# A change to a kernel

A Trainium2 kernel in raw Bass. Each change is traced through the code before it is run; then its result is given, and at the end why.

## The inputs

From the reference program:

~~~python
kernel_name = 'mk_xattn_ffn_d1_seqx_r4_aa7a8a'
~~~

The reference program's inputs, by name, type and shape:

~~~text
x: float32 [4, 512, 512]
ctx_2048: float32 [4, 512, 512]
L0_xattn_ln_w: float32 [512]
L0_xattn_ln_b: float32 [512]
L0_xattn_wq: float32 [2048, 512]
L0_xattn_wq_scale: float32 []
L0_xattn_q_in_scale: float32 [512]
L0_xattn_wqx: float32 [2048, 512]
L0_xattn_wqx_scale: float32 []
L0_xattn_qx_in_scale: float32 [512]
L0_xattn_wk: float32 [1024, 512]
L0_xattn_wk_scale: float32 []
L0_xattn_k_in_scale: float32 [512]
L0_xattn_wv: float32 [1024, 512]
L0_xattn_wv_scale: float32 []
L0_xattn_v_in_scale: float32 [512]
L0_xattn_w_kv_x: float32 [2048, 512]
L0_xattn_qln_w: float32 [128]
L0_xattn_qln_b: float32 [128]
L0_xattn_kln_w: float32 [128]
L0_xattn_kln_b: float32 [128]
L0_xattn_qxln_w: float32 [128]
L0_xattn_qxln_b: float32 [128]
L0_xattn_kxln_w: float32 [128]
L0_xattn_kxln_b: float32 [128]
L0_xattn_wproj: float32 [512, 4096]
L0_xattn_proj_w_scale: float32 []
L0_xattn_proj_in_scale: float32 []
L0_xattn_proj_smooth: float32 [4096]
L0_ffn_wq_gate: int32 [1408, 512]
L0_ffn_s_gate: float32 [1408]
L0_ffn_wq_up: int32 [1408, 512]
L0_ffn_s_up: float32 [1408]
L0_ffn_wq_down: int32 [512, 1408]
L0_ffn_s_down: float32 [512]
~~~

## The kernel

This version passes the check below. Parts that the changes do not touch are left out, as marked.

~~~python
from contextlib import ExitStack
import numpy as np
import concourse.bass as bass
from concourse import mybir
F32 = mybir.dt.float32
BF16 = mybir.dt.bfloat16
I16 = mybir.dt.int16
I32 = mybir.dt.int32
ALU = mybir.AluOpType
ACT = mybir.ActivationFunctionType
AX_X = mybir.AxisListType.X
P = 128
B, T, DM = 4, 512, 512
NTOK = B * T
G, D = 8, 128
HPG = 2
NH = G * HPG
CH = DM // P
TT = T // P
HID = 1408
HC = HID // P
SETS = 4
GW = 8 * D
HEADS = 2 * HPG
UNITS = HEADS * TT
TILES = 2 * TT
EPS = 1e-5
FP8_MAX = 448.0
EXPONENT = 0x7F80
# ... lines 30 to 35 stand in the diff
                  ("smooth", NH * 2), ("s_gate", HC), ("s_up", HC), ("proj_in", 1), ("proj_w", 1)):
    COLS[_name] = (sum(n for _, n in COLS.values()), _n)
NCOLS = sum(n for _, n in COLS.values())
def block_kernel(nc, x, ctx_t, w_group, w_proj, w_gate, w_up, w_down, cols, s_down, out):
    x_tiles = x.rearrange("(b t p) d -> b p t d", b=B, p=P)
    out_tiles = out.rearrange("(b t p) d -> b t p d", b=B, p=P)
    ctx_chunks = ctx_t.rearrange("(c p) t -> c p t", p=P)
    wg_chunks = w_group.rearrange("g (c p) n -> g c p n", p=P)
    heads_dram = nc.dram_tensor("quantised_heads", (B, G, P, HEADS * T), BF16, kind="Internal").ap()
    stack = ExitStack()
    with stack:
        def sb(name, shape, dt):
            return stack.enter_context(nc.sbuf_tensor(name, shape, dt))
        def psum(name):
            return stack.enter_context(nc.psum_tensor(name, [P, 512], F32))
        def sem(name):
# ... lines 52 to 61 stand in the diff
        pscale = sb("pscale", [P, 1], F32)
        centre = sb("centre", [P, 8], F32)
        minus_half = sb("minus_half", [P, 8], F32)
        stats = sb("stats", [P, TT, 6], F32)
        moments = sb("moments", [P, TT, 2], F32)
        spread = sb("spread", [P, TT], F32)
        rstd = sb("rstd", [P, TT], F32)
        w_sum = sb("w_sum", [P, 8], F32)
        w_mean = sb("w_mean", [P, 8], F32)
        neg_max = sb("neg_max", [P, 4], F32)
        p_sum = sb("p_sum", [P, 4], F32)
# ... lines 73 to 90 left out
        def c_(name, i=0, n=1):
            at = COLS[name][0] + i
            return col[:, at:at + n]
        carve = Carve(wide)
        xq = carve([SETS, CH, NTOK], BF16)
        ctx_hi = carve([CH, NTOK], BF16)
        ctx_lo = carve([CH, NTOK], BF16)
        PART, PAR = CH * GW, 2 * CH * GW
        w_bf = carve([2 * PAR], BF16)
        carve = Carve(wide)
        wp = carve([G * HEADS, DM], BF16)
        wgu = carve([CH, 2 * HID], BF16)
        wd = carve([HC, DM], BF16)
        stage = carve([2, 4096], F32)
        h_hi = carve([HC, T], BF16)
        h_lo = carve([HC, T], BF16)
        zt_hi = carve([CH, T], BF16)
        zt_lo = carve([CH, T], BF16)
        carve = Carve(stage.rearrange("p a b -> p (a b)").bitcast(BF16))
        silu = carve([2, T], F32)
        hid = carve([2, T], F32)
        scaled = carve([2, DM], F32)
        carve = Carve(local)
# ... lines 114 to 124 stand in the diff
        v_hi = carve([2, 2, TT, D], BF16)
        v_lo = carve([2, 2, TT, D], BF16)
        pt_hi = carve([2, TT, T], BF16)
        pt_lo = carve([2, TT, T], BF16)
        heads = carve([HEADS, T], BF16)
        y = carve([2, T], BF16)
        mag = carve([T], BF16)
        summed = carve([T], BF16)
# ... lines 133 to 136 left out
        p_norm = carve([2, T], F32)
        carve = Carve(local)
        heads_in = carve([G, HEADS, T], BF16)
        x1 = carve([2 * TT * DM], F32)
        x_res = carve([TT, DM], F32)
        z3 = carve([TT, DM], F32)
        y_out = carve([2, DM], F32)
        sdown = carve([DM], F32)
        ps_s = [psum(f"ps_s{i}") for i in range(2)]
        ps_pt = [psum(f"ps_pt{i}") for i in range(2)]
        ps_pj = [psum(f"ps_pj{i}") for i in range(2)]
# ... lines 148 to 153 stand in the diff
        ident_zero = sem("ident_zero")
        ones_set = sem("ones_set")
        const_ready = sem("const_ready")
        scales_ready = sem("scales_ready")
        x_loaded = sem("x_loaded")
        ctx_loaded = sem("ctx_loaded")
        ctx_hi_done = sem("ctx_hi_done")
        ctx_lo_done = sem("ctx_lo_done")
        ln_step = sem("ln_step")
        ln_var = sem("ln_var")
# ... lines 164 to 170 stand in the diff
        w_loaded = sem("w_loaded")
        w_step = sem("w_step")
        w_centred = sem("w_centred")
        w_scaled = sem("w_scaled")
        w_hi_done = sem("w_hi_done")
        w_ready = sem("w_ready")
# ... lines 177 to 179 left out
        vlo_done = sem("vlo_done")
# ... lines 181 to 194 left out
        ptlo_done = sem("ptlo_done")
        pv_done = sem("pv_done")
        y_done = sem("y_done")
        heads_done = sem("heads_done")
        heads_stored = sem("heads_stored")
# ... lines 200 to 218 left out
        out_stored = [sem(f"out_stored{i}") for i in range(2)]
        LN_STEPS = 2 * TT
        QUANT_STEPS = 4
        N_STAGE, PROJ_PIECES, GATE_UP_PIECES = 10, 4, 4
        SLOTS = B * UNITS
# ... lines 224 to 231 stand in the diff
        STAGE_SLOTS = [SLOTS - UNITS + 2 + 3 * n for n in range(PROJ_PIECES)]
        CONVERT_LAG = 6
        def slots(last):
            return range(SLOTS + (TAIL if last else 0))
        def unit_at(slot, lag, first):
            u = slot - lag
            return [u] if u < SLOTS and (u >= 0 or not first) else []
        def head_at(slot, lag, first):
            u = slot - lag - (TT - 1)
            return [u // TT] if u % TT == 0 and u < SLOTS and (u >= 0 or not first) else []
        def tile_at(slot, lag, first, last):
            k, odd = divmod(slot - lag - 1, 2)
            n = GROUP_TILES - TILES if last else GROUP_TILES
            return [k] if not odd and k < n and (k >= 0 or not first) else []
        def prep_at(slot, lag, last):
            return [c for c in range(CH) if PREP_FIRST + PREP_STEP * c + lag == slot and not last]
        def tile_place(k):
            return (k // TILES + 1) % 2, k % TILES
        def stage_pieces(wp_d, wg_d, wu_d, wd_d):
# ... lines 251 to 254 left out
            for k, src in enumerate((wg_d, wu_d)):
                v = src.rearrange("(c p) n -> p c n", p=P)
# ... lines 257 to 260 left out
            pieces.append((v[:, 6:HC], wd[:, 6:HC], -128.0))
            return pieces
# ... lines 263 to 278 stand in the diff
                src, dst, _ = pieces[n]
                if n >= 2:
                    sp.wait_ge(stage_done, n - 1)
                rows, width = src.shape[1], src.shape[2]
                view = stage[:, n % 2, 0:rows * width].bitcast(src.dtype)
                sp.dma_start(view.rearrange("p (r w) -> p r w", w=width), src).then_inc(stage_loaded[n % 2], 16)
            pieces = stage_pieces(w_proj, w_gate, w_up, w_down)
# ... lines 286 to 294 stand in the diff
                            dst = heads_dram[H // HEADS % B, bass.ds(g + H // GROUP_HEADS, 1)]
                            sp.dma_start(dst.rearrange("o p n -> (o p) n"), heads.rearrange("p h t -> p (h t)"))\
                                .then_inc(heads_stored, 16)
                    if last and slot in STAGE_SLOTS:
                        if slot == STAGE_SLOTS[0]:
                            sp.wait_ge(proj_done, GROUP_TILES * G)
                        stage_load(STAGE_SLOTS.index(slot))
            group(0, True, False)
            with sp.Fori(1, G - 1) as g:
                group(g, False, False)
            group(G - 1, False, True)
            sp.wait_ge(heads_done, B * HEADS * G)
            sp.dma_start(sdown[:], s_down).then_inc(sdown_in, 16)
            sp.wait_ge(heads_stored, 16 * (B * G + FREE))
            sp.dma_start(heads_in.rearrange("p g h t -> p g (h t)"),
                         heads_dram[0].rearrange("g p n -> p g n")).then_inc(heads_back, 16)
            sp.dma_start(x_res[:], x_tiles[0]).then_inc(x_back, 16)
            for n in range(PROJ_PIECES, N_STAGE):
                stage_load(n)
            def store(b, tt):
                sp.wait_ge(out_ready, TT * b + tt + 1)
                dst = out_tiles[b, tt] if isinstance(b, int) else out_tiles[bass.ds(b, 1), tt].rearrange("o p d -> (o p) d")
                sp.dma_start(dst, y_out[:, tt % 2]).then_inc(out_stored[tt % 2], 16)
            with sp.Fori(1, B) as b:
                sp.wait_ge(pj_done, TT * b)
                sp.dma_start(heads_in.rearrange("p g h t -> p g (h t)"),
                             heads_dram[bass.ds(b, 1)].rearrange("o g p n -> p (o g) n")).then_inc(heads_back, 16)
                sp.wait_ge(x1_done, TT * b)
                sp.dma_start(x_res[:], x_tiles[bass.ds(b, 1)].rearrange("o p t d -> (o p) t d")).then_inc(x_back, 16)
                for tt in range(TT):
                    store(b - 1, tt)
            for tt in range(TT):
                store(B - 1, tt)
            for stored in out_stored:
                sp.wait_ge(stored, 16 * (B * TT // 2 + FREE))
# ... lines 330 to 349 stand in the diff
                dst = ps_pj[i % 2]
                if half == 0 and not (isinstance(t, int) and t < 2):
                    pe.wait_ge(qn_done, t - 1)
                cross = i >= TT
                jobs = []
                if not cross:
                    jobs.append((0, 256, [(xq[:, 0, c, tok], c, part) for c in range(CH) for part in range(2)]))
                    jobs.append((256, 128, [(xq[:, 2, c, tok], c, part) for c in range(CH) for part in range(2)]))
                    jobs.append((384, 128, [(xq[:, 3, c, tok], c, part) for c in range(CH) for part in range(2)]))
                else:
                    jobs.append((0, 256, [(xq[:, 1, c, tok], c, part) for c in range(CH) for part in range(2)]))
                    jobs.append((256, 256, [(ctx_hi[:, c, tok], c, part) for c in range(CH) for part in range(2)] +
                                           [(ctx_lo[:, c, tok], c, 0) for c in range(CH)]))
                for at, n, terms in (jobs[:1] if half == 0 else jobs[1:]):
                    for k, (lhs, c, part) in enumerate(terms):
                        last = mm(dst[:, at:at + n], lhs, w_at(par, part, c, cross * 512 + at, n),
# ... lines 366 to 368 left out
            def turn_qk(i, t):
                pe.wait_ge(qn_done, t + 1)
                pe.wait_ge(full_done, t)
# ... lines 372 to 378 stand in the diff
                for half in range(2):
                    project(0, i, half, 0, i)
                if i >= 1:
                    turn_qk(i - 1, i - 1)
            turn_qk(TILES - 1, TILES - 1)
            def group(g, first, last):
                for slot in slots(last):
                    for u in unit_at(slot, 0, first):
                        b, head, qt = u // UNITS, u // TT % HEADS, u % TT
                        cross, hh = head // HPG, head % HPG
                        if u % (UNITS // 2) == 0:
                            pe.wait_ge(qklo_done, TILES * (B * g + b) + TT * (1 + cross))
                        if not first or u >= 2:
                            pe.wait_ge(exp_done, SLOTS * g + u - 1)
                        qs = slice(qt * P, (qt + 1) * P)
                        q_h, q_l = qk_hi[:, b % 2, cross, hh, qs], qk_lo[:, b % 2, cross, hh, qs]
                        k_h, k_l = qk_hi[:, b % 2, cross, 2], qk_lo[:, b % 2, cross, 2]
# ... lines 396 to 401 stand in the diff
                            pe.wait_ge(ptlo_done, SLOTS * g + u - 1)
                        for tc in range(TT):
                            last_tr = tr(ps_pt[u % 2][:, tc * P:(tc + 1) * P], p_norm[:, u % 2, tc * P:(tc + 1) * P],
                                         ident[:])
# ... lines 406 to 430 stand in the diff
                group(g, False, False)
            group(G - 1, False, True)
            def out_projection(b):
                pe.wait_ge(heads_back, 16 * (b + 1))
                for tt in range(TT):
                    if tt >= 2:
                        pe.wait_ge(x1_done, TT * b + tt - 1)
                    for f in range(G * HEADS):
                        last = mm(ps_s[tt % 2][:], heads_in[:, f // HEADS, f % HEADS, tt * P:(tt + 1) * P], wp[:, f],
# ... lines 440 to 446 stand in the diff
                    for c in range(CH):
                        last = tr(ps_pt[tt % 2][:, c * P:(c + 1) * P], z3[:, tt, c * P:(c + 1) * P], ident[:])
# ... lines 449 to 477 left out
            with pe.Fori(1, B) as b:
# ... lines 479 to 482 left out
            down(B - 1, False)
        @block.scalar
        def _(act):
            a = nc.scalar.activation
            act.sem_inc(y_done, FREE)
# ... lines 488 to 508 stand in the diff
                a(sq[:], ps_pj[i % 2][:, 0:3 * D], ACT.Square).then_inc(sq_done, 1)
            def v_part(b, i, t):
                a(v_hi[:, b % 2, i // TT, i % TT], ps_pj[i % 2][:, 3 * D:4 * D], ACT.Copy).then_inc(vhi_done, 1)
            def qk_part(b, i, t):
                act.wait_ge(qt_done, t + 1)
                act.wait_ge(qklo_done, t)
                cross, ts = i // TT, slice((i % TT) * P, (i % TT + 1) * P)
                w, bias = qscaled[:, 2 * cross:2 * cross + 1], qscaled[:, 2 * cross + 1:2 * cross + 2]
                kw, kb = ("kxln_w", "kxln_b") if cross else ("kln_w", "kln_b")
# ... lines 518 to 521 left out
                a(qk_full[:, 2 * D:3 * D], k_in, ACT.Identity, bias=c_(kb), scale=c_(kw)).then_inc(full_done, 1)
            act.wait_ge(xq_done, B * CH)
# ... lines 524 to 529 left out
            def convert(n):
                src, dst, offset = stage_pieces(w_proj, w_gate, w_up, w_down)[n]
                act.wait_ge(stage_loaded[n % 2], 16 * (n // 2 + 1))
                rows, width = src.shape[1], src.shape[2]
                raw = stage[:, n % 2, 0:rows * width].bitcast(src.dtype).rearrange("p (r w) -> p r w", w=width)
                a(dst, raw, ACT.Copy, bias=offset).then_inc(stage_done, 1)
            def group(g, first, last):
                for slot in slots(last):
                    for u in unit_at(slot, EXP_LAG, first):
                        act.wait_ge(max_done, SLOTS * g + u + 1)
                        if not first or u >= 2:
                            act.wait_ge(norm_done, SLOTS * g + u - 1)
                        a(p_exp[:, u % 2], ps_s[u % 2][:], ACT.Exp, bias=neg_max[:, u % 4:u % 4 + 1],
                          accum_out=p_sum[:, u % 4:u % 4 + 1]).then_inc(exp_done, 1)
                    for k in tile_at(slot, SQ_LAG, first, last):
                        b, i = tile_place(k)
                        t = GROUP_TILES * g + TILES + k
                        squares(i, t)
# ... lines 548 to 553 stand in the diff
                        if qt == 0 and (not first or H >= 2):
                            act.wait_ge(pv_done, GROUP_HEADS * g + H - 1)
                        a(pt_hi[:, H % 2, :, qt * P:(qt + 1) * P], ps_pt[u % 2].rearrange("p (c t) -> p c t", c=TT),
# ... lines 557 to 569 stand in the diff
            with act.Fori(1, G - 1) as g:
                group(g, False, False)
# ... lines 572 to 574 left out
            def finish(b):
                for tt in range(TT):
                    act.wait_ge(z3t_done, TT * b + tt + 1)
                    a(zt_hi[:, :, tt * P:(tt + 1) * P], ps_pt[tt % 2].rearrange("p (c t) -> p c t", c=CH), ACT.Copy)\
                        .then_inc(zthi_done, 1)
                def h_part(m):
                    act.wait_ge(hid_done, HC * b + m + 1)
                    a(h_hi[:, m], hid[:, m % 2], ACT.Copy).then_inc(hhi_done, 1)
                for m in range(HC):
# ... lines 584 to 586 left out
                    a(silu[:, m % 2], ps_pj[m % 2][:], ACT.Silu, scale=c_("s_gate", m)).then_inc(silu_done, 1)
# ... lines 588 to 590 left out
            with act.Fori(0, B) as b:
                finish(b)
        @block.gpsimd
        def _(pool):
# ... lines 595 to 597 left out
                                    pattern=[[-1, P]], channel_multiplier=1).then_inc(const_ready, 1)
            nc.gpsimd.memset(minus_half[:], -0.5).then_inc(const_ready, 1)
# ... lines 600 to 622 stand in the diff
            def qk_rest(b, i, t):
                pool.wait_ge(full_done, t + 1)
                cross, ts = i // TT, slice((i % TT) * P, (i % TT + 1) * P)
                tt_(qk_lo[:, b % 2, cross, :, ts], qk_full[:].rearrange("p (h t) -> p h t", h=3),
                    qk_hi[:, b % 2, cross, :, ts], ALU.subtract).then_inc(qklo_done, 1)
            for i in range(TILES):
# ... lines 629 to 631 left out
            qk_rest(0, TILES - 1, TILES - 1)
            def group(g, first, last):
                for slot in slots(last):
                    for k in tile_at(slot, REST_LAG, first, last):
                        qk_rest(*tile_place(k), GROUP_TILES * g + TILES + k)
                    for u in unit_at(slot, EXP_LAG, first):
                        pool.wait_ge(rsum_done, SLOTS * g + u + 1)
                        if not first or u >= 2:
                            pool.wait_ge(pt_done, SLOTS * g + u - 1)
                        tt_(p_norm[:, u % 2], p_exp[:, u % 2], r_sum[:, u % 4:u % 4 + 1].to_broadcast([P, T]), ALU.mult)\
                            .then_inc(norm_done, 1)
# ... lines 643 to 649 stand in the diff
            with pool.Fori(1, G - 1) as g:
                group(g, False, False)
            group(G - 1, False, True)
            with pool.Fori(0, B) as b:
                power(2 * B + b)
                for m in range(HC):
                    pool.wait_ge(hhi_done, HC * b + m + 1)
                    tt_(h_lo[:, m], hid[:, m % 2], h_hi[:, m], ALU.subtract).then_inc(hlo_done, 1)
# ... lines 658 to 669 stand in the diff
                v.tensor_scalar(qscaled[:, k:k + 1], c_(name), float(D) ** -0.5, None, ALU.mult)
# ... lines 671 to 705 stand in the diff
                dve.wait_ge(quant_step, at + 1)
                v.tensor_scalar(magnitude.bitcast(I16), val.bitcast(I16), EXPONENT, None, ALU.bitwise_and)\
                    .then_inc(quant_step, 1)
                dve.wait_ge(quant_step, at + 2)
                v.tensor_scalar(magnitude, magnitude, MIN_BINADE, KEEP4, ALU.max, ALU.mult).then_inc(quant_step, 1)
                dve.wait_ge(quant_step, at + 3)
                v.tensor_tensor(total, val, magnitude, ALU.add).then_inc(quant_step, 1)
                dve.wait_ge(quant_step, at + 4)
                if free:
                    free()
                shape = dst.shape
                if len(shape) == 3:
# ... lines 718 to 749 stand in the diff
                    .then_inc(red_done, 1)
                dve.wait_ge(red_done, t + 1)
                v.tensor_scalar(head_var[:, i % 2, 0:3], sq_sum[:, i % 2, 0:3], 1.0 / D, EPS, ALU.mult, ALU.add)\
                    .then_inc(var_done, 1)
            def v_rest(b, i, t):
                dve.wait_ge(vhi_done, t + 1)
                v.tensor_tensor(v_lo[:, b % 2, i // TT, i % TT], ps_pj[i % 2][:, 3 * D:4 * D],
                                v_hi[:, b % 2, i // TT, i % TT], ALU.subtract).then_inc(vlo_done, 1)
            def head_norm(i, t):
                dve.wait_ge(rstd_done, t + 1)
                if not isinstance(t, int) or t >= 2:
                    dve.wait_ge(qt_done, t - 1)
                v.tensor_tensor(qn[:, i % 2].rearrange("p (h d) -> p h d", h=3),
                                ps_pj[i % 2][:, 0:3 * D].rearrange("p (h d) -> p h d", h=3),
                                head_rstd[:, i % 2, 0:3].unsqueeze(2).to_broadcast([P, 3, D]), ALU.mult)\
                    .then_inc(qn_done, 1)
            for i in range(TILES):
                head_variance(i, i)
                v_rest(0, i, i)
# ... lines 769 to 774 stand in the diff
                        dst = slice(qt * P, (qt + 1) * P)
                        v.tensor_tensor(pt_lo[:, H % 2, :, dst], ps_pt[u % 2].rearrange("p (c t) -> p c t", c=TT),
                                        pt_hi[:, H % 2, :, dst], ALU.subtract).then_inc(ptlo_done, 1)
                    for u in unit_at(slot, 0, first):
                        dve.wait_ge(s_done, SLOTS * g + u + 1)
                        v.tensor_reduce(neg_max[:, u % 4:u % 4 + 1], ps_s[u % 2][:], AX_X, ALU.max, negate=True)\
                            .then_inc(max_done, 1)
# ... lines 782 to 797 stand in the diff
                        def stored():
# ... lines 799 to 804 stand in the diff
            group(G - 1, False, True)
            def x1_at(b, tt):
                if isinstance(b, int):
                    at = (b % 2) * TT * DM + tt * DM
                    return x1[:, at:at + DM]
                return x1[:, bass.ds((b % 2) * (TT * DM) + tt * DM, DM)]
            def residual(b):
# ... lines 812 to 817 left out
                dve.sem_inc(waited_dve, 1)
                layer_norm(2 * B + b, lambda tt: x1_at(b, tt), z3)
            def output(b):
                for tt in range(TT):
                    dve.wait_ge(down_done, TT * b + tt + 1)
                    v.tensor_tensor(scaled[:, tt % 2], ps_s[tt % 2][:], sdown[:], ALU.mult).then_inc(scaled_done, 1)
                    dve.wait_ge(scaled_done, TT * b + tt + 1)
                    dve.wait_ge(out_stored[tt % 2], 16 * (TT // 2 * b + tt // 2 + FREE))
                    v.tensor_tensor(y_out[:, tt % 2], scaled[:, tt % 2], x1_at(b, tt), ALU.add).then_inc(out_ready, 1)
            def hidden(b):
                for tt in range(TT):
                    dve.wait_ge(zthi_done, TT * b + tt + 1)
                    dst = slice(tt * P, (tt + 1) * P)
                    v.tensor_tensor(zt_lo[:, :, dst], ps_pt[tt % 2].rearrange("p (c t) -> p c t", c=CH), zt_hi[:, :, dst],
                                    ALU.subtract).then_inc(ztlo_done, 1)
                for m in range(HC):
# ... lines 834 to 837 left out
                    v.scalar_tensor_tensor(hid[:, m % 2], ps_up[m % 2][:], c_("s_up", m), silu[:, m % 2],
                                           ALU.mult, ALU.mult).then_inc(hid_done, 1)
# ... lines 840 to 847 left out
def kernel(**inputs):
# ... lines 849 to 861 left out
    def column(v):
# ... lines 863 to 891 left out
~~~

## The check

Each version is built for the chip and then run in the instruction-level simulator with its race detector on. The run must end, and the outputs must be finite and agree with the reference within bounds. A version can fail by a data race, a semaphore race, a deadlock, NaN or inf, wrong values, a read of memory that it has not written, or a refusal by the build. The simulator fills memory that was never written with NaN and refuses most reads of bytes that still belong to an earlier tile.

## Change 1, to the kernel above

~~~diff
--- before.py
+++ after.py
@@ -30,6 +30,8 @@
 MIN_BINADE = 2.0 ** -6
 KEEP4 = 24.0
 FREE = 1
+W_FREE = 2
+Z_FREE = 2 * 2
 COLS = {}
 for _name, _n in (("ln_w", CH), ("ln_b", CH), ("in_scale", SETS * CH), ("w_scale", SETS), ("qln_w", 1), ("qln_b", 1),
                   ("qxln_w", 1), ("qxln_b", 1), ("kln_w", 1), ("kln_b", 1), ("kxln_w", 1), ("kxln_b", 1),
@@ -52,10 +54,9 @@
             return stack.enter_context(nc.semaphore(name))
         wide = sb("wide", [P, 65536], BF16)
         local = sb("local", [P, 35840], BF16)
-        w_raw = sb("w_raw", [P, GW], F32)
+        w_raw = sb("w_raw", [P, 2 * GW], F32)
         ident = sb("ident", [P, P], F32)
         col = sb("col", [P, NCOLS], F32)
-        rscale = sb("rscale", [P, SETS * CH], F32)
         wscale = sb("wscale", [P, CH * 8], F32)
         rsmooth = sb("rsmooth", [P, NH * 2], F32)
         qscaled = sb("qscaled", [P, 4], F32)
@@ -114,11 +115,13 @@
         x_in = carve([2, TT, DM], F32)
         z1 = carve([TT, DM], F32)
         z2 = carve([TT, DM], F32)
-        ln_t = carve([2, T], F32)
         y4 = carve([2, SETS * T], BF16)
         mag4 = carve([SETS * T], BF16)
         sum4 = carve([SETS * T], BF16)
         ctx_raw = carve([NTOK], F32)
+        rscale = carve([SETS * CH], F32)
+        ln_scale = carve([SETS * CH], F32)
+        ln_bias = carve([SETS * CH], F32)
         carve = Carve(local)
         qk_hi = carve([2, 2, 3, T], BF16)
         qk_lo = carve([2, 2, 3, T], BF16)
@@ -148,6 +151,8 @@
         ps_qt = psum("ps_qt")
         ps_o = psum("ps_o")
         ps_up = [ps_qt, ps_o]
+        def raw(c):
+            return w_raw[:, bass.ds((c % 2) * GW, GW)]
         waited_act = sem("waited_act")
         waited_dve = sem("waited_dve")
         cols_in = sem("cols_in")
@@ -164,7 +169,6 @@
         ln_rstd = sem("ln_rstd")
         ln_z = sem("ln_z")
         zt_done = sem("zt_done")
-        lnt_done = sem("lnt_done")
         y4_done = sem("y4_done")
         quant_step = sem("quant_step")
         xq_done = sem("xq_done")
@@ -224,8 +228,8 @@
         GROUP_TILES = B * TILES
         GROUP_HEADS = B * HEADS
         EXP_LAG, TURN_LAG, SPLIT_LAG = 1, 3, 4
-        PV_LAG, Y_LAG, QUANT_LAG, STORE_LAG = 5, 6, 7, 8
-        SQ_LAG, VAR_LAG, QN_LAG, QT_LAG, QK_LAG, REST_LAG = 1, 2, 3, 4, 5, 6
+        PV_LAG, Y_LAG, QUANT_LAG, STORE_LAG = 5, 8, 9, 10
+        SQ_LAG, VAR_LAG, QN_LAG, QT_LAG, QK_LAG, REST_LAG = 1, 1, 2, 3, 4, 5
         PREP_FIRST, PREP_STEP = 4, 10
         CENTRE_LAG, SCALE_LAG, HI_LAG, LO_LAG = 1, 3, 5, 6
         TAIL = 4 + STORE_LAG
@@ -263,16 +267,18 @@
         block = stack.enter_context(nc.Block())
         @block.sync
         def _(sp):
-            for first in (x_loaded, heads_stored, *out_stored):
+            for first in (x_loaded, w_loaded, heads_stored, *out_stored):
                 sp.sem_inc(first, 16 * FREE)
             sp.dma_start(col[:], cols).then_inc(cols_in, 16)
             with sp.Fori(0, B) as b:
                 sp.wait_ge(x_loaded, 16 * (b + FREE))
+                sp.wait_ge(ln_z, 2 * b - 3 + Z_FREE)
                 x_dst = local[:, bass.ds((b % 2) * (2 * TT * DM), 2 * TT * DM)].bitcast(F32)
                 sp.dma_start(x_dst.rearrange("p (t d) -> p t d", t=TT),
                              x_tiles[bass.ds(b, 1)].rearrange("o p t d -> (o p) t d")).then_inc(x_loaded, 16)
-                sp.wait_ge(w_ready, b + FREE)
-                sp.dma_start(w_raw[:], wg_chunks[0, bass.ds(b, 1)].rearrange("o p n -> (o p) n")).then_inc(w_loaded, 16)
+                sp.wait_ge(w_loaded, 16 * (b + FREE))
+                sp.wait_ge(w_ready, b - 1 + W_FREE)
+                sp.dma_start(raw(b), wg_chunks[0, bass.ds(b, 1)].rearrange("o p n -> (o p) n")).then_inc(w_loaded, 16)
                 sp.wait_ge(ctx_lo_done, b + FREE)
                 sp.dma_start(ctx_raw[:], ctx_chunks[bass.ds(b, 1)].rearrange("o p t -> (o p) t")).then_inc(ctx_loaded, 16)
             def stage_load(n):
@@ -286,9 +292,10 @@
             def group(g, first, last):
                 for slot in slots(last):
                     for c in prep_at(slot, -PREP_FIRST, last):
-                        sp.wait_ge(w_ready, CH * g + CH + c + FREE)
+                        sp.wait_ge(w_loaded, 16 * (CH * g + CH + c + FREE))
+                        sp.wait_ge(w_ready, CH * g + CH + c - 1 + W_FREE)
                         src = wg_chunks[bass.ds(g + 1, 1), c].rearrange("o p n -> (o p) n")
-                        sp.dma_start(w_raw[:], src).then_inc(w_loaded, 16)
+                        sp.dma_start(raw(c), src).then_inc(w_loaded, 16)
                     for H in head_at(slot, STORE_LAG, first):
                         if H % HEADS == HEADS - 1:
                             sp.wait_ge(heads_done, GROUP_HEADS * g + H + 1)
@@ -330,20 +337,18 @@
         @block.tensor
         def _(pe):
             mm, tr = nc.tensor.matmul, nc.tensor.transpose
-            pe.sem_inc(zt_done, FREE)
             pe.wait_ge(const_ready, 1)
             with pe.Fori(0, B) as b:
-                pe.wait_ge(ln_z, 2 * b + 2)
+                pe.wait_ge(ln_z, 2 * b + 2 + Z_FREE)
                 for c in range(CH):
                     if c >= 2:
-                        pe.wait_ge(lnt_done, CH * b + c - 1)
+                        pe.wait_ge(y4_done, CH * b + c - 1)
                     for tt in range(TT):
                         last = tr(ps_pt[c % 2][:, tt * P:(tt + 1) * P], z2[:, tt, c * P:(c + 1) * P], ident[:])
                     last.then_inc(zt_done, 1)
             def w_at(par, part, c, at, n):
                 start = part * PART + c * GW + at
-                return w_bf[:, bass.ds(par * PAR + start, n)] if not isinstance(par, int) else \
-                    w_bf[:, par * PAR + start:par * PAR + start + n]
+                return w_bf[:, bass.ds(par * PAR, PAR)][:, start:start + n]
             def project(b, i, half, par, t):
                 c0 = i % TT
                 tok = slice(b * T + c0 * P, b * T + (c0 + 1) * P)
@@ -372,7 +377,7 @@
                 for h in range(3):
                     last = tr(ps_qt[:, h * D:(h + 1) * D], qn[:, i % 2, h * D:(h + 1) * D], ident[:])
                 last.then_inc(qt_done, 1)
-            pe.wait_ge(w_ready, CH + FREE)
+            pe.wait_ge(w_ready, CH + W_FREE)
             pe.wait_ge(xq_done, B * CH)
             pe.wait_ge(ctx_lo_done, CH + FREE)
             for i in range(TILES):
@@ -396,6 +401,20 @@
                         mm(ps_s[u % 2][:], q_h, k_h, start=True, stop=False)
                         mm(ps_s[u % 2][:], q_h, k_l, start=False, stop=False)
                         mm(ps_s[u % 2][:], q_l, k_h, start=False, stop=True).then_inc(s_done, 1)
+                    for u in unit_at(slot, PV_LAG + TT - 1, first):
+                        H, tc = u // TT, u % TT
+                        b, head = H // HEADS, H % HEADS
+                        cross = head // HPG
+                        if tc == 0:
+                            pe.wait_ge(ptlo_done, SLOTS * g + TT * (H + 1))
+                            pe.wait_ge(y_done, GROUP_HEADS * g + H + FREE)
+                        vh, vl = v_hi[:, b % 2, cross, tc], v_lo[:, b % 2, cross, tc]
+                        ph, pl = pt_hi[:, H % 2, tc], pt_lo[:, H % 2, tc]
+                        mm(ps_o[:], vh, ph, start=(tc == 0), stop=False)
+                        mm(ps_o[:], vh, pl, start=False, stop=False)
+                        last_mm = mm(ps_o[:], vl, ph, start=False, stop=(tc == TT - 1))
+                        if tc == TT - 1:
+                            last_mm.then_inc(pv_done, 1)
                     for u in unit_at(slot, TURN_LAG, first):
                         pe.wait_ge(norm_done, SLOTS * g + u + 1)
                         if not first or u >= 2:
@@ -406,25 +425,11 @@
                         last_tr.then_inc(pt_done, 1)
                     for k in tile_at(slot, QT_LAG, first, last):
                         turn_qk(tile_place(k)[1], GROUP_TILES * g + TILES + k)
-                    for H in head_at(slot, PV_LAG, first):
-                        b, head = H // HEADS, H % HEADS
-                        cross = head // HPG
-                        pe.wait_ge(ptlo_done, SLOTS * g + TT * (H + 1))
-                        pe.wait_ge(y_done, GROUP_HEADS * g + H + FREE)
-                        if head % HPG == 0:
-                            pe.wait_ge(vlo_done, TILES * (B * g + b) + TT * (1 + cross))
-                        for tc in range(TT):
-                            vh, vl = v_hi[:, b % 2, cross, tc], v_lo[:, b % 2, cross, tc]
-                            ph, pl = pt_hi[:, H % 2, tc], pt_lo[:, H % 2, tc]
-                            mm(ps_o[:], vh, ph, start=(tc == 0), stop=False)
-                            mm(ps_o[:], vh, pl, start=False, stop=False)
-                            last_mm = mm(ps_o[:], vl, ph, start=False, stop=(tc == TT - 1))
-                        last_mm.then_inc(pv_done, 1)
                     k, half = slot // 2, slot % 2
                     if k < (GROUP_TILES - TILES if last else GROUP_TILES):
                         b, i = k // TILES, k % TILES
                         if k == GROUP_TILES - TILES and half == 0:
-                            pe.wait_ge(w_ready, CH * g + 2 * CH + FREE)
+                            pe.wait_ge(w_ready, CH * g + 2 * CH + W_FREE)
                         project((b + 1) % B, i, half, (g + 1) % 2 if b == B - 1 else g % 2, GROUP_TILES * g + TILES + k)
             group(0, True, False)
             with pe.Fori(1, G - 1) as g:
@@ -440,7 +445,7 @@
                                   start=(f == 0), stop=(f == G * HEADS - 1))
                     last.then_inc(pj_done, 1)
             def turn_z(b):
-                pe.wait_ge(ln_z, 2 * B + b + 1)
+                pe.wait_ge(ln_z, 2 * B + b + 1 + Z_FREE)
                 for tt in range(TT):
                     if tt >= 2:
                         pe.wait_ge(ztlo_done, TT * b + tt - 1)
@@ -488,21 +493,25 @@
             def weight_hi(par, c, count):
                 act.wait_ge(w_scaled, count)
                 act.sem_inc(waited_act, 1)
-                a(w_bf[:, bass.ds(par * PAR + c * GW, GW)], w_raw[:], ACT.Copy).then_inc(w_hi_done, 1)
+                a(w_bf[:, bass.ds(par * PAR + c * GW, GW)], raw(c), ACT.Copy).then_inc(w_hi_done, 1)
             act.wait_ge(scales_ready, 1)
             with act.Fori(0, B) as b:
                 for c in range(CH):
-                    act.wait_ge(lnt_done, CH * b + c + 1)
+                    act.wait_ge(zt_done, CH * b + c + 1)
                     if c >= 2:
                         act.wait_ge(xq_done, CH * b + c - 1)
                     for s in range(SETS):
-                        last = a(y4[:, c % 2, s * T:(s + 1) * T], ln_t[:, c % 2], ACT.Copy,
-                                 scale=rscale[:, s * CH + c:s * CH + c + 1])
+                        k = s * CH + c
+                        last = a(y4[:, c % 2, s * T:(s + 1) * T], ps_pt[c % 2][:], ACT.Identity,
+                                 scale=ln_scale[:, k:k + 1], bias=ln_bias[:, k:k + 1])
                     last.then_inc(y4_done, 1)
-                weight_hi(0, b, b + 1)
-                act.wait_ge(ctx_loaded, 16 * (b + 1))
-                act.sem_inc(waited_act, 1)
-                a(ctx_hi[:, bass.ds(b, 1)].rearrange("p o t -> p (o t)"), ctx_raw[:], ACT.Copy).then_inc(ctx_hi_done, 1)
+                    if c == 1:
+                        act.wait_ge(ctx_loaded, 16 * (b + 1))
+                        act.sem_inc(waited_act, 1)
+                        a(ctx_hi[:, bass.ds(b, 1)].rearrange("p o t -> p (o t)"), ctx_raw[:], ACT.Copy)\
+                            .then_inc(ctx_hi_done, 1)
+                    if c == 2:
+                        weight_hi(0, b, b + 1)
             def squares(i, t):
                 act.wait_ge(proj_done, t + 1)
                 act.wait_ge(red_done, t)
@@ -548,6 +557,13 @@
                         v_part(b, i, t)
                     for k in tile_at(slot, QK_LAG, first, last):
                         qk_part(*tile_place(k), GROUP_TILES * g + TILES + k)
+                    for H in head_at(slot, Y_LAG, first):
+                        act.wait_ge(pv_done, GROUP_HEADS * g + H + 1)
+                        if not first or H >= 2:
+                            act.wait_ge(heads_done, GROUP_HEADS * g + H - 1)
+                        act.sem_inc(waited_act, 1)
+                        column = HEADS * (g + H // GROUP_HEADS) + H % HEADS
+                        a(y[:, H % 2], ps_o[:], ACT.Copy, scale=rsmooth[:, bass.ds(column, 1)]).then_inc(y_done, 1)
                     for u in unit_at(slot, TURN_LAG, first):
                         H, qt = u // TT, u % TT
                         act.wait_ge(pt_done, SLOTS * g + u + 1)
@@ -557,13 +573,6 @@
                           ACT.Copy).then_inc(pthi_done, 1)
                     for c in prep_at(slot, HI_LAG, last):
                         weight_hi((g + 1) % 2, c, CH * g + CH + c + 1)
-                    for H in head_at(slot, Y_LAG, first):
-                        act.wait_ge(pv_done, GROUP_HEADS * g + H + 1)
-                        if not first or H >= 2:
-                            act.wait_ge(heads_done, GROUP_HEADS * g + H - 1)
-                        act.sem_inc(waited_act, 1)
-                        column = HEADS * (g + H // GROUP_HEADS) + H % HEADS
-                        a(y[:, H % 2], ps_o[:], ACT.Copy, scale=rsmooth[:, bass.ds(column, 1)]).then_inc(y_done, 1)
                     if last and slot - CONVERT_LAG in STAGE_SLOTS:
                         convert(STAGE_SLOTS.index(slot - CONVERT_LAG))
             group(0, True, False)
@@ -600,23 +609,38 @@
             tt_ = nc.gpsimd.tensor_tensor
             def spread_cols(v):
                 return v.unsqueeze(2).to_broadcast([P, 8, D])
-            w3 = w_raw[:].rearrange("p (k d) -> p k d", k=8)
-            def weight_centre(count):
+            def by_head(c):
+                return raw(c).rearrange("p (k d) -> p k d", k=8)
+            def weight_centre(c, count):
                 pool.wait_ge(w_step, 2 * count)
-                tt_(w3, w3, spread_cols(w_mean[:]), ALU.subtract).then_inc(w_centred, 1)
+                tt_(by_head(c), by_head(c), spread_cols(w_mean[:]), ALU.subtract).then_inc(w_centred, 1)
             def weight_scale(c, count):
                 pool.wait_ge(w_centred, count)
-                tt_(w3, w3, spread_cols(wscale[:, bass.ds(8 * c, 8)]), ALU.mult).then_inc(w_scaled, 1)
+                tt_(by_head(c), by_head(c), spread_cols(wscale[:, bass.ds(8 * c, 8)]), ALU.mult).then_inc(w_scaled, 1)
             def power(n):
                 pool.wait_ge(ln_var, n + 1)
                 tt_(rstd[:], spread[:], minus_half[:, 0:TT], ALU.pow).then_inc(ln_rstd, 1)
             pool.wait_ge(const_ready, 2)
             pool.wait_ge(scales_ready, 1)
-            with pool.Fori(0, B) as b:
-                power(2 * b)
-                power(2 * b + 1)
-                weight_centre(b + 1)
+            power(0)
+            power(1)
+            def prepare_weights(b):
+                weight_centre(b, b + 1)
                 weight_scale(b, b + 1)
+            def rests(b):
+                pool.wait_ge(w_hi_done, b + 1)
+                tt_(w_bf[:, bass.ds(b * GW + PART, GW)], raw(b), w_bf[:, bass.ds(b * GW, GW)], ALU.subtract)\
+                    .then_inc(w_ready, 1)
+                pool.wait_ge(ctx_hi_done, b + 1)
+                tt_(ctx_lo[:, bass.ds(b, 1)].rearrange("p o t -> p (o t)"), ctx_raw[:],
+                    ctx_hi[:, bass.ds(b, 1)].rearrange("p o t -> p (o t)"), ALU.subtract).then_inc(ctx_lo_done, 1)
+            with pool.Fori(0, B - 1) as b:
+                power(2 * b + 2)
+                prepare_weights(b)
+                power(2 * b + 3)
+                rests(b)
+            prepare_weights(B - 1)
+            rests(B - 1)
             def head_power(i, t):
                 pool.wait_ge(var_done, t + 1)
                 tt_(head_rstd[:, i % 2, 0:3], head_var[:, i % 2, 0:3], minus_half[:, 0:3], ALU.pow).then_inc(rstd_done, 1)
@@ -643,7 +667,7 @@
                     for k in tile_at(slot, VAR_LAG, first, last):
                         head_power(tile_place(k)[1], GROUP_TILES * g + TILES + k)
                     for c in prep_at(slot, CENTRE_LAG, last):
-                        weight_centre(CH * g + CH + c + 1)
+                        weight_centre(c, CH * g + CH + c + 1)
                     for c in prep_at(slot, SCALE_LAG, last):
                         weight_scale(c, CH * g + CH + c + 1)
             group(0, True, False)
@@ -658,12 +682,13 @@
         @block.vector
         def _(dve):
             v = nc.vector
-            dve.sem_inc(w_ready, FREE)
+            dve.sem_inc(w_ready, W_FREE)
+            dve.sem_inc(ln_z, Z_FREE)
             dve.sem_inc(ctx_lo_done, FREE)
             v.memset(centre[:], 1.0 / D).then_inc(ones_set, 1)
             dve.wait_ge(ones_set, 1)
             dve.wait_ge(cols_in, 16)
-            v.reciprocal(rscale[:], c_("in_scale", 0, SETS * CH))
+            v.reciprocal(rscale, c_("in_scale", 0, SETS * CH)).then_inc(ones_set, 1)
             v.reciprocal(rsmooth[:], c_("smooth", 0, NH * 2))
             v.tensor_tensor(pscale[:], c_("proj_in"), c_("proj_w"), ALU.mult)
             for k, name in enumerate(("qln_w", "qln_b", "qxln_w", "qxln_b")):
@@ -671,35 +696,46 @@
             v.memset(centre[:, 3:4], 0.0)
             v.memset(centre[:, 7:8], 0.0)
             v.memset(wscale[:], 1.0).then_inc(ones_set, 1)
-            dve.wait_ge(ones_set, 2)
+            dve.wait_ge(ones_set, 3)
+            for s in range(SETS):
+                sets = slice(s * CH, (s + 1) * CH)
+                v.tensor_tensor(ln_scale[:, sets], c_("ln_w", 0, CH), rscale[:, sets], ALU.mult)
+                v.tensor_tensor(ln_bias[:, sets], c_("ln_b", 0, CH), rscale[:, sets], ALU.mult)
             for k, s in ((0, 0), (1, 0), (2, 2), (3, 3), (4, 1), (5, 1)):
-                last = v.tensor_scalar(wscale[:].rearrange("p (c k) -> p c k", k=8)[:, :, k], c_("in_scale", s * CH, CH), c_("w_scale", s), None, ALU.mult)
+                last = v.tensor_scalar(wscale[:].rearrange("p (c k) -> p c k", k=8)[:, :, k], c_("in_scale", s * CH, CH),
+                                       c_("w_scale", s), None, ALU.mult)
             last.then_inc(scales_ready, 1)
             dve.wait_ge(scales_ready, 1)
-            def weight_sums(count):
-                dve.wait_ge(w_loaded, 16 * count)
-                v.tensor_reduce(w_sum[:], w_raw[:].rearrange("p (k d) -> p k d", k=8), AX_X, ALU.add).then_inc(w_step, 1)
+            def weight_sums(c, count):
+                dve.wait_ge(w_loaded, 16 * (count + FREE))
+                v.tensor_reduce(w_sum[:], raw(c).rearrange("p (k d) -> p k d", k=8), AX_X, ALU.add).then_inc(w_step, 1)
                 dve.wait_ge(w_step, 2 * count - 1)
                 v.tensor_tensor(w_mean[:], w_sum[:], centre[:], ALU.mult).then_inc(w_step, 1)
             def weight_lo(par, c, count):
                 dve.wait_ge(w_hi_done, count)
                 hi = w_bf[:, bass.ds(par * PAR + c * GW, GW)]
                 lo = w_bf[:, bass.ds(par * PAR + c * GW + PART, GW)]
-                v.tensor_tensor(lo, w_raw[:], hi, ALU.subtract).then_inc(w_ready, 1)
-            def layer_norm(n, src, dst):
+                v.tensor_tensor(lo, raw(c), hi, ALU.subtract).then_inc(w_ready, 1)
+            def ln_stats(src):
                 for tt in range(TT):
                     v.bn_stats(stats[:, tt], src(tt)).then_inc(ln_step, 1)
+            def ln_variance(n):
                 dve.wait_ge(ln_step, LN_STEPS * n + TT)
                 dve.sem_inc(waited_dve, 1)
                 for tt in range(TT):
                     v.bn_aggr(moments[:, tt], stats[:, tt]).then_inc(ln_step, 1)
                 dve.wait_ge(ln_step, LN_STEPS * (n + 1))
                 v.tensor_scalar(spread[:], moments[:, :, 1], EPS, None, ALU.add).then_inc(ln_var, 1)
+            def ln_apply(n, src, dst):
                 dve.wait_ge(ln_rstd, n + 1)
                 for tt in range(TT):
                     last = v.tensor_scalar(dst[:, tt], src(tt), moments[:, tt, 0:1], rstd[:, tt:tt + 1],
                                            ALU.subtract, ALU.mult)
                 last.then_inc(ln_z, 1)
+            def layer_norm(n, src, dst):
+                ln_stats(src)
+                ln_variance(n)
+                ln_apply(n, src, dst)
             def quantise(n, dst, val, magnitude, total, signal, free=None):
                 at = QUANT_STEPS * n
                 v.tensor_scalar(val, val, FP8_MAX, -FP8_MAX, ALU.min, ALU.max).then_inc(quant_step, 1)
@@ -718,32 +754,39 @@
                     total = total.rearrange("p (s t) -> p s t", t=shape[2])
                     magnitude = magnitude.rearrange("p (s t) -> p s t", t=shape[2])
                 v.tensor_tensor(dst, total, magnitude, ALU.subtract).then_inc(signal, 1)
-            with dve.Fori(0, B) as b:
-                dve.wait_ge(x_loaded, 16 * (b + 1 + FREE))
+            def x_at(b):
+                xb = local[:, bass.ds((b % 2) * (2 * TT * DM), 2 * TT * DM)].bitcast(F32)
+                return lambda tt: xb[:, tt * DM:(tt + 1) * DM]
+            def z1_at(tt):
+                return z1[:, tt]
+            def quantise_chunk(b, c):
+                dve.wait_ge(y4_done, CH * b + c + 1)
+                quantise(CH * b + c, xq[:, :, c, bass.ds(b * T, T)], y4[:, c % 2], mag4, sum4, xq_done)
+            dve.wait_ge(x_loaded, 16 * (1 + FREE))
+            layer_norm(0, x_at(0), z1)
+            dve.wait_ge(ln_z, 1 + Z_FREE)
+            layer_norm(1, z1_at, z2)
+            with dve.Fori(0, B - 1) as b:
+                weight_sums(b, b + 1)
+                n = 2 * b + 2
+                dve.wait_ge(x_loaded, 16 * (b + 2 + FREE))
                 dve.sem_inc(waited_dve, 1)
-                xb = local[:, bass.ds((b % 2) * (2 * TT * DM), 2 * TT * DM)].bitcast(F32)
-                layer_norm(2 * b, lambda tt: xb[:, tt * DM:(tt + 1) * DM], z1)
-                dve.wait_ge(ln_z, 2 * b + 1)
-                dve.wait_ge(zt_done, CH * b + FREE)
+                ln_stats(x_at(b + 1))
+                quantise_chunk(b, 0)
+                ln_variance(n)
+                quantise_chunk(b, 1)
+                ln_apply(n, x_at(b + 1), z1)
+                dve.wait_ge(ln_z, n + 1 + Z_FREE)
                 dve.sem_inc(waited_dve, 1)
-                layer_norm(2 * b + 1, lambda tt: z1[:, tt], z2)
-                def quantise_chunk(c):
-                    dve.wait_ge(y4_done, CH * b + c + 1)
-                    quantise(CH * b + c, xq[:, :, c, bass.ds(b * T, T)], y4[:, c % 2], mag4, sum4, xq_done)
-                for c in range(CH):
-                    dve.wait_ge(zt_done, CH * b + c + 1 + FREE)
-                    if c >= 2:
-                        dve.wait_ge(y4_done, CH * b + c - 1)
-                    v.tensor_scalar(ln_t[:, c % 2], ps_pt[c % 2][:], c_("ln_w", c), c_("ln_b", c), ALU.mult, ALU.add)\
-                        .then_inc(lnt_done, 1)
-                    if c >= 1:
-                        quantise_chunk(c - 1)
-                quantise_chunk(CH - 1)
-                weight_sums(b + 1)
-                weight_lo(0, b, b + 1)
-                dve.wait_ge(ctx_hi_done, b + 1)
-                v.tensor_tensor(ctx_lo[:, bass.ds(b, 1)].rearrange("p o t -> p (o t)"), ctx_raw[:],
-                                ctx_hi[:, bass.ds(b, 1)].rearrange("p o t -> p (o t)"), ALU.subtract).then_inc(ctx_lo_done, 1)
+                ln_stats(z1_at)
+                quantise_chunk(b, 2)
+                ln_variance(n + 1)
+                quantise_chunk(b, 3)
+                dve.wait_ge(zt_done, CH * (b + 1))
+                ln_apply(n + 1, z1_at, z2)
+            weight_sums(B - 1, B)
+            for c in range(CH):
+                quantise_chunk(B - 1, c)
             def head_variance(i, t):
                 dve.wait_ge(sq_done, t + 1)
                 v.tensor_reduce(sq_sum[:, i % 2, 0:3], sq[:].rearrange("p (h d) -> p h d", h=3), AX_X, ALU.add)\
@@ -769,6 +812,10 @@
                 head_norm(i, i)
             def group(g, first, last):
                 for slot in slots(last):
+                    for k in tile_at(slot, QN_LAG, first, last):
+                        b, i = tile_place(k)
+                        v_rest(b, i, GROUP_TILES * g + TILES + k)
+                        head_norm(i, GROUP_TILES * g + TILES + k)
                     for u in unit_at(slot, SPLIT_LAG, first):
                         H, qt = u // TT, u % TT
                         dve.wait_ge(pthi_done, SLOTS * g + u + 1)
@@ -782,16 +829,6 @@
                     for u in unit_at(slot, EXP_LAG, first):
                         dve.wait_ge(exp_done, SLOTS * g + u + 1)
                         v.reciprocal(r_sum[:, u % 4:u % 4 + 1], p_sum[:, u % 4:u % 4 + 1]).then_inc(rsum_done, 1)
-                    for k in tile_at(slot, QN_LAG, first, last):
-                        head_norm(tile_place(k)[1], GROUP_TILES * g + TILES + k)
-                    for k in tile_at(slot, VAR_LAG, first, last):
-                        b, i = tile_place(k)
-                        head_variance(i, GROUP_TILES * g + TILES + k)
-                        v_rest(b, i, GROUP_TILES * g + TILES + k)
-                    for c in prep_at(slot, 0, last):
-                        weight_sums(CH * g + CH + c + 1)
-                    for c in prep_at(slot, LO_LAG, last):
-                        weight_lo((g + 1) % 2, c, CH * g + CH + c + 1)
                     for H in head_at(slot, QUANT_LAG, first):
                         head = H % HEADS
                         dve.wait_ge(y_done, GROUP_HEADS * g + H + 1 + FREE)
@@ -799,6 +836,12 @@
                             if head == 0:
                                 dve.wait_ge(heads_stored, 16 * (B * g + H // HEADS + FREE))
                         quantise(B * CH + GROUP_HEADS * g + H, heads[:, head], y[:, H % 2], mag, summed, heads_done, stored)
+                    for c in prep_at(slot, 0, last):
+                        weight_sums(c, CH * g + CH + c + 1)
+                    for c in prep_at(slot, LO_LAG, last):
+                        weight_lo((g + 1) % 2, c, CH * g + CH + c + 1)
+                    for k in tile_at(slot, VAR_LAG, first, last):
+                        head_variance(tile_place(k)[1], GROUP_TILES * g + TILES + k)
             group(0, True, False)
             with dve.Fori(1, G - 1) as g:
                 group(g, False, False)
~~~

### Trace

1. Hunks in order.
- Constants: `W_FREE = 2`, `Z_FREE = 4`.
- `w_raw` doubles; `rscale` leaves its own tensor.
- Carve: `ln_t` goes; `rscale`, `ln_scale`, `ln_bias` enter `local`.
- `raw(c)` selects a half of `w_raw`; `lnt_done` goes.
- Lags: Y/QUANT/STORE are 8/9/10; VAR, QN, QT, QK, REST each drop by one.
- SP: initial `w_loaded`; waits on `ln_z`, `w_loaded`, `w_ready`.
- PE: transposes wait on `y4_done`; `w_at` slices twice; PV is spread over four slots, without its `vlo_done` wait.
- ACT: `y4` straight from `ps_pt`; ctx and weight highs move inside the chunk loop; y moves before `pt_hi`.
- Pool: takes the prologue low parts.
- DVE: pipelined layer norm; `v_rest` moves beside `head_norm`; group order changes.

2. Space in bytes per partition. `wide` 131072, `local` 71680, `w_raw` 8192: 210944. `ident` 512, `col` 92 columns = 368, `wscale` 128, `rsmooth` 128, `qscaled` 16, `pscale` 4, `centre` and `minus_half` 64, `stats` 96, `moments` 32, `spread` and `rstd` 32, `w_sum` and `w_mean` 64, `neg_max` and `p_sum` 32: 212420. The Trainium skill's SBUF page gives about 208 KiB usable, so about 400 remain. The later carve of `local` prints 57344 plus `p_norm` 4096; the 10240 left over equal two `p_exp` slots, `sq`, two `qn` slots and `qk_full`, so those likely sit in the four unseen carve lines. The small head statistics need little more than 100. The total is tight and not fully printed, but it appears to fit. The first carve ends at 57344 + 192, inside `local`.

3. Constants. `ones_set` receives centre 1, `rscale` 1, `wscale` 1; `dve.wait_ge(ones_set, 3)` precedes the reads of `rscale`. `ln_scale[:, sets]` at s*CH+c is ln_w[c]*rscale[s*CH+c], and ACT reads k = s*CH+c. (z*w+b)*r equals z*(w*r)+(b*r), so values shift only by rounding. ACT reads after `scales_ready`, whose increment follows on the same DVE queue.

4. Weight buffers. Load n waits `w_ready >= n+1`, with 2 given at the start. n=0 and 1 pass at once; n=2 needs 3, chunk 0 finished; n=3 needs 4; n=4 (group 0, c=0) needs 5, chunk 2, the same half. Group chunk 4(g+1)+c has the parity of c, so `raw(c)` agrees. DVE waits 16*(count+1), matching the initial 16. PE needs 4+2.

5. Could `weight_sums(1)` overwrite `w_mean` while Pool centres chunk 0? The previous guard, single buffering, is gone. DVE passes `ln_apply(3)` first, needing `ln_rstd` 4 from `power(3)`; Pool issues that after `weight_scale(0)`, which waited on `w_centred`. The read is over. For n=4, DVE has been through `head_norm`, whose `rstd_done` comes after `rests(3)` on Pool.

6. x buffers. SP waits `ln_z >= 2b+1`: b=0 and 1 are satisfied by the free 4; b=2 needs 5, LN 0 applied, the last reader of x(0); b=3 needs 7, LN 2, reader of x(1). PE waits 2b+6: two norms at b=0, eight at b=3. `turn_z` carries `Z_FREE` too.

7. `ps_pt` and `y4` across batches. Within a batch PE c=2 waits `y4_done >= 4b+1`. Chunks 0 and 1 of b+1 have no such wait. They wait on `ln_z` of LN 2b+3, which DVE issues after `quantise_chunk(b, 3)` waited `y4_done >= 4b+4`; that proves ACT's reads finished and puts the `y4` consumers ahead on DVE. `z2` is protected by `zt_done >= CH*(b+1)`, and `zt_done` no longer has a free count.

8. Does the prologue stall? b=0: ACT does chunks 0 and 1, ctx high, chunk 2, then weight high. Weight high needs Pool scale(0), after `power(2)`, which needs `ln_variance(2)`, issued before quantise chunk 1. Chunk 2's `y4_done` precedes weight high, so DVE reaches `ln_variance(3)` and frees `power(3)`; `rests(0)` then lets SP load ctx 1 and x 2. x(1) was issued before SP stopped on ctx 1. Trip b=2 needs x(3), which needs `ctx_lo_done >= 3` from `rests(1)`, already free of DVE's trip 2. After the loop `weight_sums(3)` feeds `prepare_weights(3)`. No cycle appears.

9. Layer norm state. `ln_step` moves 8 per norm and `ln_variance(n)` waits 8n+4, then 8n+8. DVE rewrites `spread` only after `ln_rstd` for the previous norm. Pool rewrites `rstd` after the next `ln_var`, queued behind the previous apply. The quantise calls keep n at 0 to 15 in order. The first two `bn_stats` lack the `waited_dve` increment that other sites have; their waits are constants and the ordering holds without it.

10. PV. Unit u = 4H+tc is issued at slot u+8, so head H runs at 4H+8 to 4H+11. ACT y at 4H+11, DVE quantise 4H+12, SP store 4H+13. The final store is SLOTS+9, under TAIL 14. At a group's slot 0, u=-8 gives H=-2, head 2, batch parity 1: correct. `ps_o` restarts only after `y_done` of H-1; banks do not mix with the interleaved work. `pt_hi[H%2]` at 4H+3 waits for PV of H-2, which PE issues at 4H+3 before its turn.

11. The dropped `vlo_done`. PV waits `ptlo_done` for unit 4H+3, issued by DVE at slot 4H+7. `v_lo` for batch b cross 0 ends at slot 16b-7 and cross 1 at 16b+1, earlier on the same DVE queue; the PSUM page calls that queue strict FIFO, so the later increment covers them. `v_hi` is covered because `v_rest` waited on `vhi_done`.

12. Overwrites of v by batch b+2: ACT `v_part` at 16b+18 for cross 0, PV's last read at 16b+15; cross 1 at 16b+26 against 16b+23. `proj_done` is raised by PE after those PV matmuls, so this is ordered by semaphore as well as by slot.

13. Tile chain: squares 2k+2, variance at the end of DVE slot 2k+2, power on Pool 2k+2, norm 2k+3, turn 2k+4, qk 2k+5, rest 2k+6. DVE waits on no Pool result between its reciprocal and variance. Project k+2 at slot 2k+4 waits `qn_done` of k; `v_rest` precedes that norm, so `ps_pj` is free. `v_rest` follows `vhi_done`, so ACT and DVE do not meet in the bank. Rest for k=8b+7 lands at 16b+20, before cross scores of batch b+1 at 16b+24.

14. Last group: SP's store for batch 2 is at slot 57, behind stage load 2 at 56, which waits for convert 0 at ACT slot 56. DVE needs the store only at slot 60. No cycle.

15. Weighing. No fault stands. The riskiest access is PV's read of `v_lo` without its own wait, closed by the `ptlo_done` wait and DVE queue order; next is `w_mean`, closed through `ln_rstd`. Unseen small tensors leave a little doubt over space. The forecast is a pass.

Verdict before the run: it passes the check (chance of passing: 85 in 100).

### Result

The version passed the check.

## Why change 1 passed

A near version failed with a semaphore race:

~~~text
SemaphoreRace: DVE (I-11432) waits for semaphore $107 x_loaded >= 16, which can be met by SP (I-80) (incremented it to 16) and also by SP (I-80) (incremented it to 32): on hardware the wait may pass after either.
~~~

From that version to this one:

~~~diff
--- before.py
+++ after.py
@@ -268,12 +268,14 @@
         @block.sync
         def _(sp):
-            for first in (heads_stored, *out_stored):
+            for first in (x_loaded, w_loaded, heads_stored, *out_stored):
                 sp.sem_inc(first, 16 * FREE)
             sp.dma_start(col[:], cols).then_inc(cols_in, 16)
             with sp.Fori(0, B) as b:
+                sp.wait_ge(x_loaded, 16 * (b + FREE))
                 sp.wait_ge(ln_z, 2 * b - 3 + Z_FREE)
                 x_dst = local[:, bass.ds((b % 2) * (2 * TT * DM), 2 * TT * DM)].bitcast(F32)
                 sp.dma_start(x_dst.rearrange("p (t d) -> p t d", t=TT),
                              x_tiles[bass.ds(b, 1)].rearrange("o p t d -> (o p) t d")).then_inc(x_loaded, 16)
+                sp.wait_ge(w_loaded, 16 * (b + FREE))
                 sp.wait_ge(w_ready, b - 1 + W_FREE)
                 sp.dma_start(raw(b), wg_chunks[0, bass.ds(b, 1)].rearrange("o p n -> (o p) n")).then_inc(w_loaded, 16)
@@ -291,4 +293,5 @@
                 for slot in slots(last):
                     for c in prep_at(slot, -PREP_FIRST, last):
+                        sp.wait_ge(w_loaded, 16 * (CH * g + CH + c + FREE))
                         sp.wait_ge(w_ready, CH * g + CH + c - 1 + W_FREE)
                         src = wg_chunks[bass.ds(g + 1, 1), c].rearrange("o p n -> (o p) n")
@@ -705,5 +708,5 @@
             dve.wait_ge(scales_ready, 1)
             def weight_sums(c, count):
-                dve.wait_ge(w_loaded, 16 * count)
+                dve.wait_ge(w_loaded, 16 * (count + FREE))
                 v.tensor_reduce(w_sum[:], raw(c).rearrange("p (k d) -> p k d", k=8), AX_X, ALU.add).then_inc(w_step, 1)
                 dve.wait_ge(w_step, 2 * count - 1)
@@ -760,5 +763,5 @@
                 dve.wait_ge(y4_done, CH * b + c + 1)
                 quantise(CH * b + c, xq[:, :, c, bass.ds(b * T, T)], y4[:, c % 2], mag4, sum4, xq_done)
-            dve.wait_ge(x_loaded, 16)
+            dve.wait_ge(x_loaded, 16 * (1 + FREE))
             layer_norm(0, x_at(0), z1)
             dve.wait_ge(ln_z, 1 + Z_FREE)
@@ -767,5 +770,5 @@
                 weight_sums(b, b + 1)
                 n = 2 * b + 2
-                dve.wait_ge(x_loaded, 16 * (b + 2))
+                dve.wait_ge(x_loaded, 16 * (b + 2 + FREE))
                 dve.sem_inc(waited_dve, 1)
                 ln_stats(x_at(b + 1))
~~~

The easiest break is two x loads in flight on one semaphore. In the prologue `sp.wait_ge(ln_z, 2 * b - 3 + Z_FREE)` asks for 1 at b=0 and 3 at b=1, and the free 4 meets both. The w and ctx waits of trip 0 are met by free counts too. `sp.wait_ge(x_loaded, 16 * (b + FREE))` keeps it right: at b=1 it asks for 32, the initial 16 plus all of x(0), so x(1) is issued only after x(0) has landed. DVE then waits for 32 and 48 in turn.

The near version has neither that wait nor the initial 16. SP's looped load I-80 can raise `x_loaded` to 16 and 32 with nothing between, and DVE's `dve.wait_ge(x_loaded, 16)`, likely I-11432, can be met by either. Separate slices of `local` protect the bytes, not the count. The rule is in the message, and the Trainium skill's DMA page agrees: engines finish independently, so a later DMA's increments can fill an earlier DMA's count. `w_loaded` has the same shape, closed in the prologue by `sp.wait_ge(w_loaded, 16 * (b + FREE))` and in the groups by `sp.wait_ge(w_loaded, 16 * (CH * g + CH + c + FREE))`.

On a chip. No chip run of this version is shown, and a pass in the simulator leaves that open.

The trace in hindsight. The forecast was right. Steps 4 and 6 decide the buffers: `w_ready` needs 3 at n=2, `ln_z` needs 5 at b=2 and 7 at b=3, and all recount. The main gap is there too: step 6 notes that b=0 and b=1 are "satisfied by the free 4" but does not ask whether both loads share `x_loaded` in flight, and the SP waits on `x_loaded` (kept from the kernel above) and on `w_loaded` (new) are never credited with ordering the increments. Step 2 rested on unseen carve lines and small tensors; the pass settles the space doubt. The pass also agrees with steps 8 and 14, which found no cycle, and with step 11 on the dropped `vlo_done` wait.

To carry over. When a load gains a second buffer and its reuse wait is loosened, check the completion semaphore as well as the bytes: where a wait counts the earlier load alone, the next load on that semaphore must be ordered after the earlier load's full count or after the wait that counts it, or each load in flight needs its own.
